# A change to a kernel

A Trainium2 kernel in Tile for eight cores. Each change is traced through the code before it is run; then its result is given, and at the end why.

## The inputs

From the reference program:

~~~python
kernel_name = 'mk_seq_postln_d1_jaxref_r8_49287e'
~~~

The reference program's inputs, by name, type and shape, before any split over the cores:

~~~text
L0_attn_hidden_states: bfloat16 [4, 512, 256]
L0_attn_w_qkv: bfloat16 [768, 256]
L0_attn_w_o: bfloat16 [256, 256]
L0_ffn_router_w: bfloat16 [256, 16]
L0_ffn_W1: bfloat16 [16, 256, 512]
L0_ffn_W2: bfloat16 [16, 512, 256]
~~~

## The kernel

This version passes the check below.

~~~python
import concourse.bass as bass
from concourse import mybir
AF = mybir.ActivationFunctionType
OP = mybir.AluOpType
BF = mybir.dt.bfloat16
F32 = mybir.dt.float32
AX = mybir.AxisListType
NH, NE, CAP, EPS = 16, 16, 64, 1e-5
def input_shard_spec():
    return {"L0_attn_hidden_states": (("core_a", "core_b"), None, None)}
def kernel(tc, ins, outs):
    nc = tc.nc
    x = ins["L0_attn_hidden_states"]
    wqkv, wo, rw = ins["L0_attn_w_qkv"], ins["L0_attn_w_o"], ins["L0_ffn_router_w"]
    W1, W2 = ins["L0_ffn_W1"], ins["L0_ffn_W2"]
    out = outs[0]
    PS = bass.MemoryType.PSUM
    from contextlib import ExitStack
    es = ExitStack()
    cst = es.enter_context(tc.tile_pool(name="cst", bufs=1))
    big = es.enter_context(tc.tile_pool(name="big", bufs=1))
    wk = es.enter_context(tc.tile_pool(name="wk", bufs=2))
    wq_sb = big.tile([128, 6, 256], BF, name="wq_sb")
    wq_v = wqkv.rearrange("(b p) h -> p b h", p=128)
    x_sb = big.tile([128, 4, 256], BF, name="x_sb")
    msk = cst.tile([128, 2], F32, name="msk")
    w1_sb = big.tile([128, NE, 2, 512], BF, name="w1_sb")
    w2_sb = big.tile([128, NE, 4, 256], BF, name="w2_sb")
    wo_sb = big.tile([128, 2, 256], BF, name="wo_sb")
    raug = cst.tile([128, 2, 17], BF, name="raug")
    nc.sync.dma_start(out=x_sb[:], in_=x[0].rearrange("(b p) h -> p b h", p=128))
    nc.scalar.dma_start(out=wq_sb[:, 0:4], in_=wq_v[:, 0:4])
    nc.sync.dma_start(out=wq_sb[:, 4:6], in_=wq_v[:, 4:6])
    nc.sync.dma_start(out=wo_sb[:], in_=wo.rearrange("(b p) h -> p b h", p=128))
    nc.sync.dma_start(out=raug[:, :, 0:16], in_=rw.rearrange("(b p) e -> p b e", p=128))
    for e0, e1 in ((0, 4), (4, 8), (8, 12), (12, 16)):
        nc.sync.dma_start(out=w1_sb[:, e0:e1], in_=W1[e0:e1].rearrange("e (b p) f -> p e b f", p=128))
    for e0, e1 in ((0, 4), (4, 8), (8, 12), (12, 14), (14, 16)):
        nc.sync.dma_start(out=w2_sb[:, e0:e1], in_=W2[e0:e1].rearrange("e (b p) f -> p e b f", p=128))
    hv = nc.vector.partition_id() % 2
    ha = nc.scalar.partition_id() % 2
    hp_ = nc.tensor.partition_id() % 2
    nc.scalar.preload_act_table(AF.Exp)
    warm = cst.tile([128, 512], BF, name="warm")
    nc.vector.memset(warm[:], 0.0)
    par = cst.tile([128, 2], F32, name="par")
    nc.vector.memset(par[:, 0:1], 0.0)
    nc.vector.memset(par[:, 1:2], 1.0)
    nc.vector.tensor_copy(msk[:, 0:1], par[:, bass.ds(hv, 1)])
    nc.vector.tensor_copy(msk[:, 1:2], par[:, bass.ds(1 - hv, 1)])
    ident = cst.tile([128, 128], BF, name="ident")
    nc.gpsimd.memset(ident[:], 1.0)
    nc.gpsimd.affine_select(out=ident[:], in_=ident[:], compare_op=OP.is_equal, fill=0.0, base=0,
                            pattern=[[-1, 128]], channel_multiplier=1)
    hmask = cst.tile([128, 8], F32, name="hmask")
    nc.gpsimd.memset(hmask[:], 0.25)
    nc.gpsimd.affine_select(out=hmask[:], in_=hmask[:], compare_op=OP.is_ge, fill=0.0, base=0,
                            pattern=[[-16, 8]], channel_multiplier=1)
    nc.gpsimd.affine_select(out=hmask[:], in_=hmask[:], compare_op=OP.is_ge, fill=0.0, base=15,
                            pattern=[[16, 8]], channel_multiplier=-1)
    causal = cst.tile([128, 128], BF, name="causal")
    nc.gpsimd.memset(causal[:], 1.0)
    nc.gpsimd.affine_select(out=causal[:], in_=causal[:], compare_op=OP.is_ge, fill=0.0, base=0,
                            pattern=[[1, 128]], channel_multiplier=-1)
    cbias = cst.tile([128, 4, 128], BF, name="cbias")
    nc.gpsimd.memset(cbias[:], 0.0)
    nc.gpsimd.affine_select(out=cbias[:], in_=cbias[:], compare_op=OP.is_ge, fill=-1e30, base=0,
                            pattern=[[0, 4], [1, 128]], channel_multiplier=-1)
    v_sb = big.tile([128, 4, NH, 17], BF, name="v_sb")
    nc.gpsimd.memset(v_sb[:, :, :, 16:17], 1.0)
    below = cst.tile([128, 128], BF, name="below")
    nc.gpsimd.memset(below[:], 1.0)
    nc.gpsimd.affine_select(out=below[:], in_=below[:], compare_op=OP.is_gt, fill=0.0, base=0,
                            pattern=[[1, 128]], channel_multiplier=-1)
    ones = cst.tile([128, 128], BF, name="ones")
    nc.gpsimd.memset(ones[:], 1.0)
    mhalf = cst.tile([128, 1], F32, name="mhalf")
    nc.gpsimd.memset(mhalf[:], -0.5)
    nc.gpsimd.memset(raug[:, :, 16:17], 1.0 / 256)
    slotno = cst.tile([128, CAP, NE], BF, name="slotno")
    nc.gpsimd.iota(slotno[:], pattern=[[1, CAP], [0, NE]], base=-256, channel_multiplier=0,
                   allow_small_or_imprecise_dtypes=True)
    wT = big.tile([128, 2, 768], BF, name="wT")
    xT = big.tile([128, 4, 2, 128], BF, name="xT")
    woM = big.tile([128, 2, 273], BF, name="woM")
    qm = big.tile([128, 2, 8, 256], BF, name="qm")
    qs = big.tile([128, 2, 256], BF, name="qs")
    kT = big.tile([128, 2, 512], BF, name="kT")
    v5 = big.tile([128, 2, NH * 17], BF, name="v5")
    csum = cst.tile([128, 16], F32, name="csum")
    at = big.tile([128, 2, 256], BF, name="at")
    atT = big.tile([128, 2, 2, 128], BF, name="atT")
    x1h = big.tile([128, 2, 256], BF, name="x1h")
    sel = big.tile([128, 2, CAP, NE], BF, name="sel")
    selw = big.tile([128, 2, CAP, NE], BF, name="selw")
    selT = big.tile([128, 2, 8, 128], BF, name="selT")
    xsT = big.tile([128, 2, NE, CAP], BF, name="xsT")
    hT = big.tile([128, NE, 4, CAP], BF, name="hT")
    y_sb = big.tile([128, 8, 256], BF, name="y_sb")
    fin = [big.tile([128, 256], BF, name=f"fin{a}") for a in range(2)]
    every = [big.tile([128, 8, 256], BF, name=f"every{a}") for a in range(2)]
    top = cst.tile([128, 2, NE], BF, name="top")
    ET = mybir.EngineType
    es.enter_context(tc.manual_schedule(engines={ET.PE, ET.Activation, ET.DVE, ET.Pool, ET.SP}))
    ps_es = ExitStack()
    ps = ps_es.enter_context(tc.tile_pool(name="ps", bufs=2, space=PS, reuse_waits="tile"))
    def bank(dt=F32, tag="m"):
        return ps.tile([128, 512 if dt == F32 else 1024], dt, name=tag, tag=tag)
    def double(dt=F32):
        return ps.tile([128, 1024 if dt == F32 else 2048], dt, name="sc", tag="sc")
    vcopy = nc.vector.tensor_copy
    acopy = nc.scalar.copy
    spare = bank(tag="o")
    def busy(n, cols=512):
        for _ in range(n):
            nc.tensor.matmul(spare[:, 0:cols], lhsT=warm[:, 0:128], rhs=warm[:, 0:cols])
    busy(6)
    spare_bf = bank(BF, tag="o")
    o_ps = [ps.tile([128, NH, 17], F32, name="o", tag="o") for i in range(2)]
    def chunks(ap):
        return ap.rearrange("p d (b c) -> p d b c", c=128)
    def transposes(tv, src, blks):
        tv = tv.rearrange("p (d b c) -> p d b c", d=2, b=len(blks))
        for i, b in enumerate(blks):
            for d in range(2):
                nc.tensor.transpose(tv[:, d, i, :], src[:, b, d * 128:(d + 1) * 128], ident[:])
        return tv
    tx = double(BF)
    for b in range(4):
        for d in range(2):
            c0 = (b * 2 + d) * 128
            nc.tensor.transpose(tx[:, c0:c0 + 128], x_sb[:, b, d * 128:(d + 1) * 128], ident[:])
    def slot(eng, s, off):
        eng(xT[:, s].rearrange("p d c -> p (d c)"), tx[:, bass.ds(off, 256)])
    slot(vcopy, 0, hv * 256)
    slot(vcopy, 1, 768 - hv * 256)
    slot(acopy, 2, 256 - ha * 256)
    slot(acopy, 3, 512 - ha * 512)
    tw = double(BF)
    vcopy(chunks(wT[:])[:, :, 0:3:2], transposes(tw[:, 0:512], wq_sb, [0, 2]))
    acopy(chunks(wT[:])[:, :, 1:4:2], transposes(tw[:, 1024:1536], wq_sb, [1, 3]))
    def project(t):
        qk = double()
        for d in range(2):
            nc.tensor.matmul(qk[:, 0:256], lhsT=wT[:, d, t * 128:(t + 1) * 128], rhs=xT[:, 0:2, d, :],
                             start=(d == 0), stop=(d == 1))
        for s0 in (0, 2):
            for d in range(2):
                nc.tensor.matmul(qk[:, 512 + s0 * 128:768 + s0 * 128],
                                 lhsT=wT[:, d, 256 + t * 128:256 + (t + 1) * 128], rhs=xT[:, s0:s0 + 2, d, :],
                                 start=(d == 0), stop=(d == 1))
        return qk
    def heads(t, js, eng):
        for j in js:
            eng.tensor_scalar(out=qm[:, t, j, :], in0=qs[:, t, :], scalar1=hmask[:, j:j + 1], scalar2=None,
                              op0=OP.mult)
    KB = {"AA": 0, "BA": 0, "BB": 128, "BC": 256, "55": 384}
    VB = {"AA": 0, "BA": 0, "BB": 1, "BC": 2}
    units = [("AA", 0), ("55", 0), ("AA", 1), ("55", 1), ("BB", 0), ("BA", 0), ("BC", 0), ("BB", 1), ("BA", 1),
             ("BC", 1)]
    started = [False, False]
    scs, pts = {}, {}
    def scores(u):
        kind, t = units[u]
        if u == 0:
            h0, h1 = bank(), bank()
            scs[u] = [h0[:], h1[:]]
            halves = scs[u]
        else:
            sc = double()
            scs[u] = [sc[:]]
            halves = [sc[:, 0:512], sc[:, 512:1024]]
        q0 = 128 - hp_ * 128 if kind == "55" else 0 if kind == "AA" else 128
        for g in range(2):
            nc.tensor.matmul(halves[g], lhsT=kT[:, t, KB[kind]:KB[kind] + 128],
                             rhs=qm[:, t, 4 * g:4 * g + 4, bass.ds(q0, 128)], start=True, stop=(kind != "AA"))
            if kind == "AA":
                nc.tensor.matmul(halves[g], lhsT=ident[:], rhs=cbias[:].rearrange("p j c -> p (j c)"),
                                 start=False, stop=True)
    def expo(u):
        pt = pts[u] = wk.tile([128, 8, 128], BF, name="pt", bufs=4)
        pf = pt[:].rearrange("p j c -> p (j c)")
        n = 1024 // len(scs[u])
        for i, piece in enumerate(scs[u]):
            nc.scalar.activation(pf[:, i * n:(i + 1) * n], piece, AF.Exp)
    def mask(u, eng):
        pt = pts[u]
        eng.tensor_tensor(out=pt[:], in0=pt[:], in1=causal[:, None, :].to_broadcast([128, 8, 128]), op=OP.mult)
    def pv(u, tiles=(0, 1)):
        kind, t = units[u]
        for a in tiles:
            if kind != "55" and a != (kind[0] == "B"):
                continue
            for j in range(8):
                hh = t * 8 + j
                v = v5[:, a, hh * 17:hh * 17 + 17] if kind == "55" else v_sb[:, VB[kind], hh, :]
                nc.tensor.matmul(o_ps[a][:, hh, :], lhsT=pts[u][:, j, :], rhs=v, start=not started[a],
                                 stop=(u == 3 + 6 * a), skip_group_check=True)
                started[a] = True
    qk0 = project(0)
    vcopy(qs[:, 0, :], qk0[:, 0:256])
    def ahead(t, j, qk):
        nc.scalar.mul(qm[:, t, j, :], qk[:, 0:256], hmask[:, j:j + 1])
    ahead(0, 4, qk0)
    ahead(0, 5, qk0)
    heads(0, range(4), nc.vector)
    acopy(kT[:, 0, 0:256], qk0[:, 512:768])
    qk1 = project(1)
    ahead(0, 6, qk0)
    ahead(0, 7, qk0)
    scores(0)
    acopy(kT[:, 0, 256:512], qk0[:, 768:1024])
    tv = transposes(spare_bf[:, 0:512], wq_sb, [4, 5])
    expo(0)
    vcopy(chunks(wT[:])[:, :, 4:6], tv)
    vcopy(qs[:, 1, :], qk1[:, 0:256])
    scores(1)
    expo(1)
    acopy(kT[:, 1, :], qk1[:, 512:1024])
    heads(1, range(8), nc.vector)
    vps = []
    for g in range(2):
        v_ps = bank()
        vps.append(v_ps)
        for i in range(2):
            for d in range(2):
                nc.tensor.matmul(v_ps[:, i * 256:(i + 1) * 256], lhsT=xT[:, 2 * g + i, d, :],
                                 rhs=wT[:, d, 512:768], start=(d == 0), stop=(d == 1))
    scores(2)
    expo(2)
    for g in range(2):
        vcopy(v_sb[:, 2 * g:2 * g + 2, :, 0:16], vps[g][:].rearrange("p (b h c) -> p b h c", b=2, h=NH))
    for i in range(2):
        nc.vector.tensor_scalar(out=v5[:, i, :], in0=v_sb[:, 3].rearrange("p h c -> p (h c)"),
                                scalar1=msk[:, i:i + 1], scalar2=None, op0=OP.mult)
    pv(0)
    scores(3)
    expo(3)
    pv(1)
    tv = transposes(bank(BF)[:, 0:512], wo_sb, [0, 1])
    vcopy(chunks(woM[:, :, 0:256]), tv)
    m_ps = bank()
    for t in range(2):
        for o in range(2):
            nc.tensor.matmul(m_ps[:, t * 17:(t + 1) * 17], lhsT=wo_sb[:, o, t * 128:(t + 1) * 128],
                             rhs=raug[:, o, :], start=(o == 0), stop=(o == 1))
    for o in range(2):
        nc.tensor.matmul(m_ps[:, 64:80], lhsT=ones[:], rhs=raug[:, o, 0:16], start=(o == 0), stop=(o == 1))
    vcopy(woM[:, :, 256:273], m_ps[:, 0:34].rearrange("p (t c) -> p t c", t=2))
    vcopy(csum[:], m_ps[:, 64:80])
    def stats(src):
        st = wk.tile([128, 6], F32, name="st")
        nc.vector.bn_stats(st[:], src)
        mv = wk.tile([128, 2], F32, name="mv")
        nc.vector.bn_aggr(mv[:], st[:])
        rstd = wk.tile([128, 1], F32, name="rstd", bufs=4)
        ve = wk.tile([128, 1], F32, name="ve")
        nc.vector.tensor_scalar_add(ve[:], mv[:, 1:2], EPS)
        nc.gpsimd.tensor_tensor(out=rstd[:], in0=ve[:], in1=mhalf[:], op=OP.pow)
        return mv, rstd
    def shift(mv, rstd):
        nb = wk.tile([128, 1], F32, name="nb", bufs=4)
        nc.vector.scalar_tensor_tensor(out=nb[:], in0=mv[:, 0:1], scalar=-1.0, in1=rstd[:], op0=OP.mult, op1=OP.mult)
        return nb
    def attn_out(a, t):
        rec = wk.tile([128, 8, 1], F32, name="rec")
        nc.vector.reciprocal(rec[:], o_ps[a][:, t * 8:t * 8 + 8, 16:17])
        nc.vector.tensor_tensor(out=at[:, a, t * 128:(t + 1) * 128].rearrange("p (h c) -> p h c", h=8),
                                in0=o_ps[a][:, t * 8:t * 8 + 8, 0:16], in1=rec[:].to_broadcast([128, 8, 16]),
                                op=OP.mult)
    def attn_turn(a, t):
        tp = bank(BF)
        nc.tensor.transpose(tp[:, 0:128], at[:, a, t * 128:(t + 1) * 128], ident[:])
        vcopy(atT[:, a, t, :], tp[:, 0:128])
    def base(a):
        mm = bank()
        blk = 3 - hp_ if a else hp_
        nc.tensor.matmul(mm[:, 0:256], lhsT=ident[:], rhs=x_sb[:, bass.ds(blk, 1), :], start=True, stop=False,
                         skip_group_check=True)
        for d in range(2):
            nc.tensor.matmul(mm[:, 256:273], lhsT=xT[:, a, d, :], rhs=raug[:, d, :], start=False, stop=False,
                             skip_group_check=True)
        return mm
    def oproj(a, t, mm):
        nc.tensor.matmul(mm[:, 0:273], lhsT=atT[:, a, t, :], rhs=woM[:, t, :], start=False, stop=(t == 1),
                         skip_group_check=True)
    def route(a, mm):
        lg = wk.tile([128, NE], F32, name="lg")
        v8 = wk.tile([128, 8], F32, name="v8")
        mv, rstd = stats(mm[:, 0:256])
        nc.vector.scalar_tensor_tensor(out=lg[:], in0=csum[:], scalar=mm[:, 272:273], in1=mm[:, 256:272],
                                       op0=OP.mult, op1=OP.subtract, reverse1=True)
        nc.vector.max(v8[:], lg[:])
        nc.vector.tensor_scalar(out=top[:, a, :], in0=lg[:], scalar1=v8[:, 1:2], scalar2=None, op0=OP.is_ge)
        rp = bank()
        if a:
            nc.tensor.matmul(rp[:, 0:16], lhsT=ones[:], rhs=top[:, 0, :], start=True, stop=False)
        nc.tensor.matmul(rp[:, 0:16], lhsT=below[:], rhs=top[:, a, :], start=(a == 0), stop=True)
        rr = wk.tile([128, NE], BF, name="rr")
        nc.vector.scalar_tensor_tensor(out=rr[:], in0=top[:, a, :], scalar=-256.0, in1=rp[:, 0:16],
                                       op0=OP.mult, op1=OP.add)
        return dict(lg=lg, v8=v8, rstd=rstd, mv=mv, rr=rr)
    def select(a, st, g):
        e = slice(g * 8, g * 8 + 8)
        nc.vector.tensor_tensor(out=sel[:, a, :, e], in0=slotno[:, :, e],
                                in1=st["rr"][:, None, e].to_broadcast([128, CAP, 8]), op=OP.is_equal)
    def normed(a, mm, st, eng):
        if eng is nc.scalar:
            nb = shift(st["mv"], st["rstd"])
            nc.scalar.activation(x1h[:, a, :], mm[:, 0:256], AF.Identity, bias=nb[:], scale=st["rstd"][:])
        else:
            nc.vector.tensor_scalar(out=x1h[:, a, :], in0=mm[:, 0:256], scalar1=st["mv"][:, 0:1],
                                    scalar2=st["rstd"][:], op0=OP.subtract, op1=OP.mult)
    def weigh(a, st):
        g = wk.tile([128, 2], F32, name="g")
        v8, lg = st["v8"], st["lg"]
        nc.vector.tensor_tensor(out=g[:, 0:1], in0=v8[:, 0:1], in1=v8[:, 1:2], op=OP.subtract)
        nc.vector.tensor_tensor(out=g[:, 0:1], in0=g[:, 0:1], in1=st["rstd"][:], op=OP.mult)
        nc.scalar.activation(g[:, 0:1], g[:, 0:1], AF.Tanh, scale=0.5)
        nc.vector.tensor_scalar(out=g[:, 1:2], in0=g[:, 0:1], scalar1=-0.5, scalar2=0.5, op0=OP.mult, op1=OP.add)
        wt = wk.tile([128, NE], F32, name="wt")
        nc.vector.tensor_scalar(out=wt[:], in0=lg[:], scalar1=v8[:, 0:1], scalar2=g[:, 0:1],
                                op0=OP.is_ge, op1=OP.mult)
        wb = wk.tile([128, NE], BF, name="wb")
        nc.vector.scalar_tensor_tensor(out=wb[:], in0=top[:, a, :], scalar=g[:, 1:2], in1=wt[:],
                                       op0=OP.mult, op1=OP.add)
        nc.vector.tensor_tensor(out=selw[:, a], in0=sel[:, a], in1=wb[:, None, :].to_broadcast([128, CAP, NE]),
                                op=OP.mult)
    def turn(a, tp):
        for pr in range(8):
            for i in range(2):
                nc.tensor.transpose(tp[i * 64:(i + 1) * 64, pr * 128:(pr + 1) * 128], selw[:, a, :, 2 * pr + i],
                                    ident[:])
        vcopy(selT[:, a].rearrange("p q t -> p (q t)"), tp[:])
    scores(4)
    pv(2)
    pv(3)
    expo(4)
    mmA = base(0)
    attn_out(0, 0)
    mask(4, nc.vector)
    attn_turn(0, 0)
    attn_out(0, 1)
    scores(5)
    attn_turn(0, 1)
    oproj(0, 0, mmA)
    oproj(0, 1, mmA)
    pv(4)
    expo(5)
    stA = route(0, mmA)
    scores(6)
    pv(5)
    expo(6)
    select(0, stA, 0)
    select(0, stA, 1)
    normed(0, mmA, stA, nc.vector)
    scores(7)
    expo(7)
    pv(6)
    mask(7, nc.vector)
    attn_out(1, 0)
    scores(8)
    expo(8)
    mmB = base(1)
    attn_turn(1, 0)
    oproj(1, 0, mmB)
    pv(7)
    weigh(0, stA)
    scores(9)
    expo(9)
    nc.scalar.preload_act_table(AF.Silu)
    pv(8)
    pv(9)
    attn_out(1, 1)
    spare = bank(tag="o")
    gp = [double() for g in range(2)]
    def gather(g, a):
        for d in range(2):
            nc.tensor.matmul(gp[g][:, d * 512:(d + 1) * 512], lhsT=x1h[:, a, d * 128:(d + 1) * 128],
                             rhs=sel[:, a, :, 8 * g:8 * g + 8].rearrange("p c e -> p e c"),
                             start=(a == 0), stop=(a == 1))
    attn_turn(1, 1)
    gather(0, 0)
    oproj(1, 1, mmB)
    gather(1, 0)
    busy(1)
    stB = route(1, mmB)
    turn(0, bank(BF))
    select(1, stB, 0)
    normed(1, mmB, stB, nc.scalar)
    select(1, stB, 1)
    busy(4)
    for g in range(2):
        gather(g, 1)
        for d in range(2):
            (acopy if d == 0 else vcopy)(xsT[:, d, 8 * g:8 * g + 8, :].rearrange("p e c -> p (e c)"),
                                         gp[g][:, d * 512:(d + 1) * 512])
    weigh(1, stB)
    ps_es.close()
    ps = es.enter_context(tc.tile_pool(name="ps2", bufs=8, space=PS, reuse_waits="tile"))
    def up(pr):
        hp = bank(tag="b")
        for i in range(2):
            e = pr * 2 + i
            for f in range(4):
                c0 = (i * 4 + f) * CAP
                for d in range(2):
                    nc.tensor.matmul(hp[:, c0:c0 + CAP], lhsT=w1_sb[:, e, d, f * 128:(f + 1) * 128],
                                     rhs=xsT[:, d, e, :], start=(d == 0), stop=(d == 1))
        nc.scalar.activation(hT[:, 2 * pr:2 * pr + 2].rearrange("p e f c -> p (e f c)"), hp[:], AF.Silu)
    def down(pr):
        yp = bank(tag="b")
        for f in range(4):
            for i in range(2):
                nc.tensor.matmul(yp[i * 64:(i + 1) * 64, 0:256],
                                 lhsT=hT[:, pr * 2 + i, f, :], rhs=w2_sb[:, pr * 2 + i, f, :],
                                 start=(f == 0), stop=(f == 3), skip_group_check=True)
        (vcopy if pr % 2 else acopy)(y_sb[:, pr, :], yp[:, 0:256])
    for pr in range(8):
        up(pr)
    turn(1, bank(BF, tag="b"))
    for pr in range(8):
        down(pr)
    cps = []
    for a in range(2):
        cp = bank(tag="b")
        cps.append(cp)
        nc.tensor.matmul(cp[:, 0:256], lhsT=ident[:], rhs=x1h[:, a, :], start=True, stop=False)
        for pr in range(8):
            nc.tensor.matmul(cp[:, 0:256], lhsT=selT[:, a, pr, :], rhs=y_sb[:, pr, :], start=False, stop=(pr == 7))
    ss = [stats(cps[a][:, 0:256]) for a in range(2)]
    for a in range(2):
        nb = shift(*ss[a])
        nc.scalar.activation(fin[a][:], cps[a][:, 0:256], AF.Identity, bias=nb[:], scale=ss[a][1][:])
    with tc.collective(replica_groups=[list(range(8))], shared_outs=[e[:] for e in every], sems=2) as cc:
        for a in range(2):
            n = cc.remote_dma_broadcast_einops(every[a][:], fin[a][:], remote_sem=cc.sems[a], repeat="R p f -> S p R f")
        for a in range(2):
            cc.wait_inc(cc.sems[a], n, acquire=[every[a][:]])
    for a in range(2):
        ev = every[a][:].rearrange("p (b h) f -> p b h f", h=2)
        for hh in range(2):
            blk = hh if a == 0 else 3 - hh
            eng = nc.sync if hh == 0 else nc.scalar
            eng.dma_start(out=out[:, blk * 128:(blk + 1) * 128, :].rearrange("b p f -> p b f"), in_=ev[:, :, hh, :])
    es.close()
~~~

## The check

Each version is built for the chip and then run in the instruction-level simulator with its race detector on. The run must end, and the outputs must be finite and agree with the reference within bounds. A version can fail by a data race, a semaphore race, a deadlock, NaN or inf, wrong values, a read of memory that it has not written, or a refusal by the build. The simulator fills memory that was never written with NaN and refuses most reads of bytes that still belong to an earlier tile. Tile gives a tile its slot at its first write; tiles of one tag take their slots in the order in which the code first writes them, while other ready work may be reordered; a deadlock over slots is found when the kernel is built. The race detector takes semaphore waits and drains, with what follows from them, as order. Queue order serves between TensorE's matmuls and transposes, except in the row-tile case below; on another engine it does not order a compute instruction's write after an earlier compute instruction's read, whatever the distance. It also counts as data races, when nothing orders them, two engines on one PSUM bank and 32-partition quadrant, reads included; two matmuls from different row tiles of one tiling mode into one bank and quadrant; and two Pool instructions in which different Q7 cores both read or both write the same 16 partitions, the cores being counted from each operand's start partition. A wait on an engine's compute instruction covers its earlier compute instructions. Most reads of SBUF or PSUM bytes last written under another tensor's name are refused, padding included.

## Change 1, to the kernel above

~~~diff
--- before.py
+++ after.py
@@ -76,6 +76,8 @@
     nc.gpsimd.memset(ones[:], 1.0)
     mhalf = cst.tile([128, 1], F32, name="mhalf")
     nc.gpsimd.memset(mhalf[:], -0.5)
+    eps = cst.tile([128, 1], F32, name="eps")
+    nc.gpsimd.memset(eps[:], EPS)
     nc.gpsimd.memset(raug[:, :, 16:17], 1.0 / 256)
     slotno = cst.tile([128, CAP, NE], BF, name="slotno")
     nc.gpsimd.iota(slotno[:], pattern=[[1, CAP], [0, NE]], base=-256, channel_multiplier=0,
@@ -101,22 +103,20 @@
     every = [big.tile([128, 8, 256], BF, name=f"every{a}") for a in range(2)]
     top = cst.tile([128, 2, NE], BF, name="top")
     ET = mybir.EngineType
-    es.enter_context(tc.manual_schedule(engines={ET.PE, ET.Activation, ET.DVE, ET.Pool, ET.SP}))
-    ps_es = ExitStack()
-    ps = ps_es.enter_context(tc.tile_pool(name="ps", bufs=2, space=PS, reuse_waits="tile"))
-    def bank(dt=F32, tag="m"):
-        return ps.tile([128, 512 if dt == F32 else 1024], dt, name=tag, tag=tag)
-    def double(dt=F32):
-        return ps.tile([128, 1024 if dt == F32 else 2048], dt, name="sc", tag="sc")
+    order = tc.manual_schedule(engines={ET.PE, ET.Activation, ET.DVE, ET.Pool, ET.SP})
+    es_m = ExitStack()
+    es_m.enter_context(order)
+    stack = ExitStack()
+    ps = stack.enter_context(tc.tile_pool(name="ps0", bufs=8, space=PS, reuse_waits="tile"))
+    def bank(dt=F32, tag="b", bufs=None):
+        return ps.tile([128, 512 if dt == F32 else 1024], dt, name=tag, tag=tag, bufs=bufs)
+    def double():
+        return ps.tile([128, 1024], F32, name="sc", tag="sc", bufs=2)
     vcopy = nc.vector.tensor_copy
     acopy = nc.scalar.copy
-    spare = bank(tag="o")
-    def busy(n, cols=512):
+    def busy(n, t, cols=512):
         for _ in range(n):
-            nc.tensor.matmul(spare[:, 0:cols], lhsT=warm[:, 0:128], rhs=warm[:, 0:cols])
-    busy(6)
-    spare_bf = bank(BF, tag="o")
-    o_ps = [ps.tile([128, NH, 17], F32, name="o", tag="o") for i in range(2)]
+            nc.tensor.matmul(t[:, 0:cols], lhsT=warm[:, 0:128], rhs=warm[:, 0:cols])
     def chunks(ap):
         return ap.rearrange("p d (b c) -> p d b c", c=128)
     def transposes(tv, src, blks):
@@ -125,31 +125,34 @@
             for d in range(2):
                 nc.tensor.transpose(tv[:, d, i, :], src[:, b, d * 128:(d + 1) * 128], ident[:])
         return tv
-    tx = double(BF)
+    busy(6, bank())
+    tx = bank(BF)
     for b in range(4):
         for d in range(2):
             c0 = (b * 2 + d) * 128
             nc.tensor.transpose(tx[:, c0:c0 + 128], x_sb[:, b, d * 128:(d + 1) * 128], ident[:])
+    tw0 = transposes(bank(BF)[:, 0:512], wq_sb, [0, 2])
+    tw1 = transposes(bank(BF)[:, 0:512], wq_sb, [1, 3])
     def slot(eng, s, off):
         eng(xT[:, s].rearrange("p d c -> p (d c)"), tx[:, bass.ds(off, 256)])
     slot(vcopy, 0, hv * 256)
     slot(vcopy, 1, 768 - hv * 256)
+    vcopy(chunks(wT[:])[:, :, 0:3:2], tw0)
     slot(acopy, 2, 256 - ha * 256)
     slot(acopy, 3, 512 - ha * 512)
-    tw = double(BF)
-    vcopy(chunks(wT[:])[:, :, 0:3:2], transposes(tw[:, 0:512], wq_sb, [0, 2]))
-    acopy(chunks(wT[:])[:, :, 1:4:2], transposes(tw[:, 1024:1536], wq_sb, [1, 3]))
-    def project(t):
-        qk = double()
-        for d in range(2):
-            nc.tensor.matmul(qk[:, 0:256], lhsT=wT[:, d, t * 128:(t + 1) * 128], rhs=xT[:, 0:2, d, :],
+    acopy(chunks(wT[:])[:, :, 1:4:2], tw1)
+    def q_project(t):
+        q = bank()
+        for d in range(2):
+            nc.tensor.matmul(q[:, 0:256], lhsT=wT[:, d, t * 128:(t + 1) * 128], rhs=xT[:, 0:2, d, :],
                              start=(d == 0), stop=(d == 1))
-        for s0 in (0, 2):
-            for d in range(2):
-                nc.tensor.matmul(qk[:, 512 + s0 * 128:768 + s0 * 128],
-                                 lhsT=wT[:, d, 256 + t * 128:256 + (t + 1) * 128], rhs=xT[:, s0:s0 + 2, d, :],
-                                 start=(d == 0), stop=(d == 1))
-        return qk
+        return q
+    def k_project(t, s0, n):
+        k = bank()
+        for d in range(2):
+            nc.tensor.matmul(k[:, 0:n * 128], lhsT=wT[:, d, 256 + t * 128:256 + (t + 1) * 128],
+                             rhs=xT[:, s0:s0 + n, d, :], start=(d == 0), stop=(d == 1))
+        return k
     def heads(t, js, eng):
         for j in js:
             eng.tensor_scalar(out=qm[:, t, j, :], in0=qs[:, t, :], scalar1=hmask[:, j:j + 1], scalar2=None,
@@ -178,7 +181,7 @@
                 nc.tensor.matmul(halves[g], lhsT=ident[:], rhs=cbias[:].rearrange("p j c -> p (j c)"),
                                  start=False, stop=True)
     def expo(u):
-        pt = pts[u] = wk.tile([128, 8, 128], BF, name="pt", bufs=4)
+        pt = pts[u] = wk.tile([128, 8, 128], BF, name="pt", bufs=5)
         pf = pt[:].rearrange("p j c -> p (j c)")
         n = 1024 // len(scs[u])
         for i, piece in enumerate(scs[u]):
@@ -197,27 +200,24 @@
                 nc.tensor.matmul(o_ps[a][:, hh, :], lhsT=pts[u][:, j, :], rhs=v, start=not started[a],
                                  stop=(u == 3 + 6 * a), skip_group_check=True)
                 started[a] = True
-    qk0 = project(0)
-    vcopy(qs[:, 0, :], qk0[:, 0:256])
-    def ahead(t, j, qk):
-        nc.scalar.mul(qm[:, t, j, :], qk[:, 0:256], hmask[:, j:j + 1])
-    ahead(0, 4, qk0)
-    ahead(0, 5, qk0)
-    heads(0, range(4), nc.vector)
-    acopy(kT[:, 0, 0:256], qk0[:, 512:768])
-    qk1 = project(1)
-    ahead(0, 6, qk0)
-    ahead(0, 7, qk0)
+    q0 = q_project(0)
+    vcopy(qs[:, 0, :], q0[:, 0:256])
+    ka = k_project(0, 0, 2)
+    acopy(kT[:, 0, 0:256], ka[:, 0:256])
+    kb = k_project(0, 2, 2)
+    q1 = q_project(1)
+    heads(0, range(6), nc.vector)
+    heads(0, (6, 7), nc.gpsimd)
+    tv = transposes(bank(BF)[:, 0:512], wq_sb, [4, 5])
     scores(0)
-    acopy(kT[:, 0, 256:512], qk0[:, 768:1024])
-    tv = transposes(spare_bf[:, 0:512], wq_sb, [4, 5])
+    acopy(kT[:, 0, 256:512], kb[:, 0:256])
+    k1 = k_project(1, 0, 4)
+    acopy(chunks(wT[:])[:, :, 4:6], tv)
     expo(0)
-    vcopy(chunks(wT[:])[:, :, 4:6], tv)
-    vcopy(qs[:, 1, :], qk1[:, 0:256])
-    scores(1)
-    expo(1)
-    acopy(kT[:, 1, :], qk1[:, 512:1024])
-    heads(1, range(8), nc.vector)
+    vcopy(qs[:, 1, :], q1[:, 0:256])
+    acopy(kT[:, 1, :], k1[:])
+    heads(1, range(5), nc.vector)
+    heads(1, (5, 6, 7), nc.gpsimd)
     vps = []
     for g in range(2):
         v_ps = bank()
@@ -226,20 +226,25 @@
             for d in range(2):
                 nc.tensor.matmul(v_ps[:, i * 256:(i + 1) * 256], lhsT=xT[:, 2 * g + i, d, :],
                                  rhs=wT[:, d, 512:768], start=(d == 0), stop=(d == 1))
-    scores(2)
-    expo(2)
     for g in range(2):
         vcopy(v_sb[:, 2 * g:2 * g + 2, :, 0:16], vps[g][:].rearrange("p (b h c) -> p b h c", b=2, h=NH))
+    stack.close()
+    ps = stack.enter_context(tc.tile_pool(name="ps1", bufs=2, space=PS, reuse_waits="tile"))
+    scores(1)
+    expo(1)
     for i in range(2):
         nc.vector.tensor_scalar(out=v5[:, i, :], in0=v_sb[:, 3].rearrange("p h c -> p (h c)"),
                                 scalar1=msk[:, i:i + 1], scalar2=None, op0=OP.mult)
+    scores(2)
+    expo(2)
+    o_ps = [ps.tile([128, NH, 17], F32, name="o", tag="o") for i in range(2)]
     pv(0)
     scores(3)
     expo(3)
     pv(1)
-    tv = transposes(bank(BF)[:, 0:512], wo_sb, [0, 1])
+    tv = transposes(bank(BF, "m")[:, 0:512], wo_sb, [0, 1])
     vcopy(chunks(woM[:, :, 0:256]), tv)
-    m_ps = bank()
+    m_ps = bank(tag="m")
     for t in range(2):
         for o in range(2):
             nc.tensor.matmul(m_ps[:, t * 17:(t + 1) * 17], lhsT=wo_sb[:, o, t * 128:(t + 1) * 128],
@@ -269,11 +274,11 @@
                                 in0=o_ps[a][:, t * 8:t * 8 + 8, 0:16], in1=rec[:].to_broadcast([128, 8, 16]),
                                 op=OP.mult)
     def attn_turn(a, t):
-        tp = bank(BF)
+        tp = bank(BF, "m")
         nc.tensor.transpose(tp[:, 0:128], at[:, a, t * 128:(t + 1) * 128], ident[:])
         vcopy(atT[:, a, t, :], tp[:, 0:128])
     def base(a):
-        mm = bank()
+        mm = bank(tag='m')
         blk = 3 - hp_ if a else hp_
         nc.tensor.matmul(mm[:, 0:256], lhsT=ident[:], rhs=x_sb[:, bass.ds(blk, 1), :], start=True, stop=False,
                          skip_group_check=True)
@@ -292,14 +297,17 @@
                                        op0=OP.mult, op1=OP.subtract, reverse1=True)
         nc.vector.max(v8[:], lg[:])
         nc.vector.tensor_scalar(out=top[:, a, :], in0=lg[:], scalar1=v8[:, 1:2], scalar2=None, op0=OP.is_ge)
-        rp = bank()
+        g = wk.tile([128, 2], F32, name="g")
+        nc.vector.tensor_tensor(out=g[:, 0:1], in0=v8[:, 0:1], in1=v8[:, 1:2], op=OP.subtract)
+        return dict(lg=lg, v8=v8, rstd=rstd, mv=mv, g=g)
+    def rank(a, st):
+        rp = bank(tag="b" if a else "m")
         if a:
             nc.tensor.matmul(rp[:, 0:16], lhsT=ones[:], rhs=top[:, 0, :], start=True, stop=False)
         nc.tensor.matmul(rp[:, 0:16], lhsT=below[:], rhs=top[:, a, :], start=(a == 0), stop=True)
-        rr = wk.tile([128, NE], BF, name="rr")
+        rr = st["rr"] = wk.tile([128, NE], BF, name="rr")
         nc.vector.scalar_tensor_tensor(out=rr[:], in0=top[:, a, :], scalar=-256.0, in1=rp[:, 0:16],
                                        op0=OP.mult, op1=OP.add)
-        return dict(lg=lg, v8=v8, rstd=rstd, mv=mv, rr=rr)
     def select(a, st, g):
         e = slice(g * 8, g * 8 + 8)
         nc.vector.tensor_tensor(out=sel[:, a, :, e], in0=slotno[:, :, e],
@@ -312,9 +320,7 @@
             nc.vector.tensor_scalar(out=x1h[:, a, :], in0=mm[:, 0:256], scalar1=st["mv"][:, 0:1],
                                     scalar2=st["rstd"][:], op0=OP.subtract, op1=OP.mult)
     def weigh(a, st):
-        g = wk.tile([128, 2], F32, name="g")
-        v8, lg = st["v8"], st["lg"]
-        nc.vector.tensor_tensor(out=g[:, 0:1], in0=v8[:, 0:1], in1=v8[:, 1:2], op=OP.subtract)
+        g, v8, lg = st["g"], st["v8"], st["lg"]
         nc.vector.tensor_tensor(out=g[:, 0:1], in0=g[:, 0:1], in1=st["rstd"][:], op=OP.mult)
         nc.scalar.activation(g[:, 0:1], g[:, 0:1], AF.Tanh, scale=0.5)
         nc.vector.tensor_scalar(out=g[:, 1:2], in0=g[:, 0:1], scalar1=-0.5, scalar2=0.5, op0=OP.mult, op1=OP.add)
@@ -326,80 +332,79 @@
                                        op0=OP.mult, op1=OP.add)
         nc.vector.tensor_tensor(out=selw[:, a], in0=sel[:, a], in1=wb[:, None, :].to_broadcast([128, CAP, NE]),
                                 op=OP.mult)
-    def turn(a, tp):
+    def turn(a, tp, eng):
         for pr in range(8):
             for i in range(2):
                 nc.tensor.transpose(tp[i * 64:(i + 1) * 64, pr * 128:(pr + 1) * 128], selw[:, a, :, 2 * pr + i],
                                     ident[:])
-        vcopy(selT[:, a].rearrange("p q t -> p (q t)"), tp[:])
+        eng(selT[:, a].rearrange("p q t -> p (q t)"), tp[:])
     scores(4)
+    attn_out(0, 0)
     pv(2)
     pv(3)
     expo(4)
+    attn_out(0, 1)
+    mask(4, nc.vector)
+    scores(5)
+    attn_turn(0, 0)
+    attn_turn(0, 1)
+    expo(5)
     mmA = base(0)
-    attn_out(0, 0)
-    mask(4, nc.vector)
-    attn_turn(0, 0)
-    attn_out(0, 1)
-    scores(5)
-    attn_turn(0, 1)
     oproj(0, 0, mmA)
     oproj(0, 1, mmA)
     pv(4)
-    expo(5)
+    scores(6)
+    expo(6)
     stA = route(0, mmA)
-    scores(6)
     pv(5)
-    expo(6)
+    scores(7)
+    expo(7)
+    rank(0, stA)
     select(0, stA, 0)
     select(0, stA, 1)
+    mask(7, nc.vector)
     normed(0, mmA, stA, nc.vector)
-    scores(7)
-    expo(7)
     pv(6)
-    mask(7, nc.vector)
-    attn_out(1, 0)
     scores(8)
     expo(8)
+    attn_out(1, 0)
     mmB = base(1)
+    pv(7)
+    scores(9)
+    weigh(0, stA)
+    expo(9)
+    nc.scalar.preload_act_table(AF.Silu)
     attn_turn(1, 0)
     oproj(1, 0, mmB)
-    pv(7)
-    weigh(0, stA)
-    scores(9)
-    expo(9)
-    nc.scalar.preload_act_table(AF.Silu)
     pv(8)
     pv(9)
     attn_out(1, 1)
-    spare = bank(tag="o")
-    gp = [double() for g in range(2)]
+    attn_turn(1, 1)
+    oproj(1, 1, mmB)
+    stB = route(1, mmB)
+    stack.close()
+    ps = stack.enter_context(tc.tile_pool(name="ps2", bufs=8, space=PS, reuse_waits="tile"))
+    gp = [bank() for g in range(4)]
     def gather(g, a):
         for d in range(2):
-            nc.tensor.matmul(gp[g][:, d * 512:(d + 1) * 512], lhsT=x1h[:, a, d * 128:(d + 1) * 128],
+            nc.tensor.matmul(gp[2 * g + d][:], lhsT=x1h[:, a, d * 128:(d + 1) * 128],
                              rhs=sel[:, a, :, 8 * g:8 * g + 8].rearrange("p c e -> p e c"),
                              start=(a == 0), stop=(a == 1))
-    attn_turn(1, 1)
     gather(0, 0)
-    oproj(1, 1, mmB)
+    rank(1, stB)
     gather(1, 0)
-    busy(1)
-    stB = route(1, mmB)
-    turn(0, bank(BF))
     select(1, stB, 0)
     normed(1, mmB, stB, nc.scalar)
     select(1, stB, 1)
-    busy(4)
+    turn(0, bank(BF), acopy)
     for g in range(2):
         gather(g, 1)
         for d in range(2):
             (acopy if d == 0 else vcopy)(xsT[:, d, 8 * g:8 * g + 8, :].rearrange("p e c -> p (e c)"),
-                                         gp[g][:, d * 512:(d + 1) * 512])
+                                         gp[2 * g + d][:])
     weigh(1, stB)
-    ps_es.close()
-    ps = es.enter_context(tc.tile_pool(name="ps2", bufs=8, space=PS, reuse_waits="tile"))
     def up(pr):
-        hp = bank(tag="b")
+        hp = bank()
         for i in range(2):
             e = pr * 2 + i
             for f in range(4):
@@ -409,7 +414,7 @@
                                      rhs=xsT[:, d, e, :], start=(d == 0), stop=(d == 1))
         nc.scalar.activation(hT[:, 2 * pr:2 * pr + 2].rearrange("p e f c -> p (e f c)"), hp[:], AF.Silu)
     def down(pr):
-        yp = bank(tag="b")
+        yp = bank()
         for f in range(4):
             for i in range(2):
                 nc.tensor.matmul(yp[i * 64:(i + 1) * 64, 0:256],
@@ -418,20 +423,26 @@
         (vcopy if pr % 2 else acopy)(y_sb[:, pr, :], yp[:, 0:256])
     for pr in range(8):
         up(pr)
-    turn(1, bank(BF, tag="b"))
+    turn(1, bank(BF), vcopy)
+    nc.scalar.preload_act_table(AF.Sqrt)
     for pr in range(8):
         down(pr)
-    cps = []
+    mvs = []
     for a in range(2):
-        cp = bank(tag="b")
-        cps.append(cp)
+        cp = bank()
         nc.tensor.matmul(cp[:, 0:256], lhsT=ident[:], rhs=x1h[:, a, :], start=True, stop=False)
         for pr in range(8):
             nc.tensor.matmul(cp[:, 0:256], lhsT=selT[:, a, pr, :], rhs=y_sb[:, pr, :], start=False, stop=(pr == 7))
-    ss = [stats(cps[a][:, 0:256]) for a in range(2)]
-    for a in range(2):
-        nb = shift(*ss[a])
-        nc.scalar.activation(fin[a][:], cps[a][:, 0:256], AF.Identity, bias=nb[:], scale=ss[a][1][:])
+        st = wk.tile([128, 6], F32, name="st")
+        nc.vector.bn_stats(st[:], cp[:, 0:256])
+        mv = wk.tile([128, 2], F32, name="mv")
+        nc.vector.bn_aggr(mv[:], st[:])
+        sd = wk.tile([128, 2], F32, name="sd")
+        nc.scalar.activation(sd[:, 0:1], mv[:, 1:2], AF.Sqrt, bias=eps[:])
+        nc.vector.reciprocal(sd[:, 1:2], sd[:, 0:1])
+        nc.vector.tensor_scalar(out=fin[a][:], in0=cp[:, 0:256], scalar1=mv[:, 0:1], scalar2=sd[:, 1:2],
+                                op0=OP.subtract, op1=OP.mult)
+    es_m.close()
     with tc.collective(replica_groups=[list(range(8))], shared_outs=[e[:] for e in every], sems=2) as cc:
         for a in range(2):
             n = cc.remote_dma_broadcast_einops(every[a][:], fin[a][:], remote_sem=cc.sems[a], repeat="R p f -> S p R f")
@@ -443,4 +454,5 @@
             blk = hh if a == 0 else 3 - hh
             eng = nc.sync if hh == 0 else nc.scalar
             eng.dma_start(out=out[:, blk * 128:(blk + 1) * 128, :].rearrange("b p f -> p b f"), in_=ev[:, :, hh, :])
+    stack.close()
     es.close()
~~~

### Trace

**Step 1. The hunks in order.**
- `eps`: new [128,1] F32 constant in `cst`, set by Pool.
- Schedule and PSUM: `order` sits in `es_m`. Pool `ps0` has 8 bufs under tag `b`, and `double()` has tag `sc`, 2 bufs. `spare` and the early `o_ps` go.
- `tx`, `tw0`, `tw1` become single banks; `project` splits into `q_project` and `k_project`.
- `pt` goes from 4 to 5 bufs.
- `heads` is shared between DVE and Pool, and `ahead` goes.
- `ps0` closes after the `v_sb` copies. `ps1` opens with tags `sc`, `o`, `m`.
- `route` splits into `route` and `rank`; `g` is allocated in `route`.
- The unit sequence is reordered. `ps1` closes after `route(1, mmB)`, and `ps2` opens with 8 bufs of `b`; `gp` is four banks.
- `turn` takes a copy engine.
- The tail uses `AF.Sqrt`, `reciprocal` and a DVE `tensor_scalar`. `es_m.close()` comes before the collective.

**Step 2. `ps0` slots.** First writes under `b` in order are: busy 1, `tx` 2, `tw0` 3, `tw1` 4, `q0` 5, `ka` 6, `kb` 7, `q1` 8, `tv` 9, `h0` 10, `h1` 11, `k1` 12, `v_ps` 13 and 14. Tile 9 can reuse the busy bank, which nobody reads. Tiles 10 to 14 reuse `tx`, `tw0`, `tw1`, `q0`, `ka`, whose readers all stand earlier: the slot copies, the `wT` copies, `vcopy(qs[:, 0, :], ...)` and `acopy(kT[:, 0, 0:256], ...)`. None of those readers waits on a later PE instruction, so no slot cycle appears.

**Step 3. Do DVE and ACT collide on `tx`?** Eight transposes fill columns 0 to 1023 in bf16, exactly 2 KiB. Both engines read that one bank. The Trainium skill's PSUM page counts read against read as a collision. Both accesses go through one tile, and Tile serializes two engines on one bank within a tensor. Closed.

**Step 4. Projection values.** `0:3:2` fills chunks 0 and 2 from weight blocks 0 and 2; `1:4:2` fills 1 and 3. Thus q uses chunks 0 and 1, k uses 2 and 3, and v uses 4 and 5. `k_project(1, 0, 4)` writes 512 F32 columns, one full bank. `scores(1)` reads `kT[:, 0, 384:512]`, written by the `kb` copy before it. Every column read is covered.

**Step 5. Pool heads.** `heads(0, (6, 7), nc.gpsimd)` reads `qs` and `hmask` and writes `qm`, all SBUF at partition 0. PSUM is not involved. Each Q7 core stays on its own 16 partitions, and j slices differ from DVE's. For t=1, 0..4 and 5..7 cover all eight.

**Step 6. `ps1` space and leftovers.** `sc` is 2 × 2 banks, `o` 2, `m` 2: eight banks. Does any `bank()` there fall to the default `b`? `attn_turn`, `base`, `wo` and `m_ps` say `m`, and `rank(0)` selects `"m"`. No ninth bank. All `ps0` tiles have their last reads before `stack.close()`: `expo(0)`, the slot copies and the `wT`, `qs`, `kT` and `v_sb` copies.

**Step 7. `m` slots.** The order is `wo`, `m_ps`, turn 00, turn 01, `mmA`, `rp`, `mmB`, turn 10, turn 11. While `mmA` lives only `rp` needs another slot. Base(1) can take the slot freed by `rr`; turn 10 takes the one freed by `normed(0)` or vice versa. Turn 11 takes turn 10's after its `atT` copy. Strict rotation would give turn 11 the slot of `mmB`, but the earlier code already held `mmA` across turn 00 and turn 01 in a two-slot tag, and Tile allocates from a free pool. No deadlock.

**Step 8. `sc` and `pt`.** `scores(3)` needs `expo(1)`, `scores(5)` needs `expo(3)`, `scores(9)` needs `expo(7)`; each is earlier. Five `pt` slots: `expo(5)` reuses unit 0's, freed by `pv(0)`. Fine.

**Step 9. Is `attn_out(0, 0)` too early before `pv(2)`?** Heads 0..7 of tile 0 get units 0 and 1 only. `pv(0)` and `pv(1)` precede. `pv(2)` writes columns for heads 8..15, and only the first matmul of tile 0 has start, so no bits are cleared under it. PE writes and DVE reads of that bank are serialized. `attn_out(0, 1)` follows `pv(3)`; `attn_out(1, 0)` follows units 1, 4, 5, 6; `attn_out(1, 1)` follows unit 9. `mask(4)` and `mask(7)` precede their `pv`. Values hold.

**Step 10. `rank` and `g`.** `rank(0)` writes `st["rr"]` before `select(0, ...)`; `rank(1)` before `select(1, ...)`. `g` has two slots for two tiles.

**Step 11. `mmB` after its pool closes.** `stack.close()` follows `route(1, mmB)`, yet `normed(1, mmB, stB, nc.scalar)` reads `mm[:, 0:256]` later. Does a `ps2` tile overwrite it, or wait for it in a cycle? A cycle would need `gp[0]`, `gp[1]` or `rp` in its bank. Then `gather(0, 0)` or `rank(1)` would wait for `normed(1)`, whose `shift` on DVE follows `select(1, stB, 0)`, which needs `rr` from `rank(1)`.

With tags laid out in first-write order, `sc` takes banks 0–3, `o` 4–5, `m` 6–7. In `ps2`, `gp` takes 0–3, `rp` 4, `turn(0)` 5, `up(0)` 6, `up(1)` 7. So the bank of `mmB` goes to an `up`. Up needs `xsT`, which needs `gather(g, 1)`, which needs `x1h[:, 1]` written by `normed(1)`. The read is ordered before that write by dataflow, even without a release. The release of a tile depends on all its accessors, and `reuse_waits="tile"` is set. The layout and whether the builder accepts the late read are not shown; this is the residual risk.

**Step 12. `ps2` later slots.** `gp` 4, `rp`, `turn(0)`, then `up(0)`, `up(1)` fill eight; `up(2)` can reuse the bank of `rp`, read for `rr`. `turn(1)`, `down` and `cp` reuse banks whose copies are earlier. `turn(0)` reads `selw` from `weigh(0)`, long before.

**Step 13. Tail.** `eps` is written by Pool under its own name. `sd[:, 0:1]` is written before `reciprocal` reads it, and column 1 before `tensor_scalar`. That instruction has one PSUM tensor and two F32 SBUF scalars. The result is (x − mean)/sqrt(var + eps), as before. `fin` is complete before the broadcast through tracked accesses. Closing the manual order before the collective removes no dependency.

**Step 14. Space.** Growth is one `pt` slot of 2048 bytes and a few small tiles. The large weights take 64 KiB and the rest well under 100 KiB, far from the limit.

**Step 15. Weighing.** No certain fault was found. The riskiest access is the read of `mmB` after `stack.close()`; it is closed by `xsT` depending on `x1h[:, 1]` before any `up` reaches that bank. Should it fail, a deadlock over the bank is likeliest. The forecast is a pass with moderate confidence.

Verdict before the run: it passes the check (chance of passing: 62 in 100).

### Result

The version deadlocked.

~~~text
concourse.bass_interp.DeadlockException: Deadlock detected!
Core 0, ins I-539, BassTilePoolBoundary (release boundary of pool ps1) from kernel.py::385 deadlocked waiting for instruction I-559, InstActivation from kernel.py::318 to complete in instruction I-539
Core 0, ins I-539, BassTilePoolBoundary (release boundary of pool ps1) from kernel.py::385 deadlocked waiting for instruction I-981, BassTileRelease from test.py::544 to start in instruction I-539
Core 0, ins I-540, BassTilePoolBoundary (alloc boundary of pool ps2) from kernel.py::386 deadlocked waiting for instruction I-539, BassTilePoolBoundary (release boundary of pool ps1) from kernel.py::385 to start in instruction I-540
Core 0, ins I-547, InstMatmult from kernel.py::390 deadlocked waiting for instruction I-540, BassTilePoolBoundary (alloc boundary of pool ps2) from kernel.py::386 to complete in instruction I-547
Core 0, ins I-548, InstMatmult from kernel.py::390 deadlocked waiting for instruction I-540, BassTilePoolBoundary (alloc boundary of pool ps2) from kernel.py::386 to complete in instruction I-548
Core 0, ins I-548, InstMatmult from kernel.py::390 deadlocked waiting for instruction I-547, InstMatmult from kernel.py::390 to start in instruction I-548
Core 0, ins I-550, InstMatmult from kernel.py::306 deadlocked waiting for instruction I-540, BassTilePoolBoundary (alloc boundary of pool ps2) from kernel.py::386 to complete in instruction I-550
Core 0, ins I-550, InstMatmult from kernel.py::306 deadlocked waiting for instruction I-548, InstMatmult from kernel.py::390 to start in instruction I-550
Core 0, ins I-551, InstMatmult from kernel.py::307 deadlocked waiting for instruction I-540, BassTilePoolBoundary 
~~~

## Trying a fix

I-539, the release boundary of `ps1`, waits for I-559, the Activation in `normed`, and for release I-981, likely `mmB`'s. The change moved the second `stack.close()` ahead of `normed(1, mmB, stB, nc.scalar)`, the only remaining reader of a `ps1` tile. I-540, the boundary of `ps2`, waits for I-539; the gather matmuls I-547 and I-548 and the rank matmul I-550 wait for I-540. The later `normed` stands behind `select(1, stB, 0)`, whose `rr` needs `rank(1)`, closing a cycle. Step 11 weighed only bank reuse and missed this whole-pool boundary. The message is cut at I-551. The read must precede the close; moving `normed` supplies that and keeps the four `gp` banks together with `rank(1)` in `ps2`. No tile of `ps0` is read after its close.

~~~diff
--- before.py
+++ after.py
@@ -383,4 +383,5 @@
     oproj(1, 1, mmB)
     stB = route(1, mmB)
+    normed(1, mmB, stB, nc.scalar)
     stack.close()
     ps = stack.enter_context(tc.tile_pool(name="ps2", bufs=8, space=PS, reuse_waits="tile"))
@@ -395,5 +396,4 @@
     gather(1, 0)
     select(1, stB, 0)
-    normed(1, mmB, stB, nc.scalar)
     select(1, stB, 1)
     turn(0, bank(BF), acopy)
~~~

`normed(1)` needs only `mmB`, `mv` and `rstd`, all ready after `route(1, mmB)`, so the `ps1` boundary no longer waits on `ps2` work. No tile or byte is added, and `x1h[:, 1]` is still written before its gather. Risks are faults the deadlock hid: the `m` slots while `mmB` lives, the late `ps2` close after the manual order ends, and the new Sqrt tail. None shows a cycle or wrong value in the code. Chance of passing: 84 in 100.

The patched version passed the check.

The run confirms that moving `normed(1, mmB, stB, nc.scalar)` ahead of the close removes the deadlock and that nothing behind it fails the check; it was not run on a chip. The patch cures the fault. "The read must precede the close" is stricter than the cycle asks: a read after the close is safe from it as long as neither its data nor the manual engine order makes it wait for work in `ps2`, so placing `normed` after the close but ahead of `rank(1, stB)` would also break this cycle; that was not tried. Moving `rank(1, stB)` and `select(1, stB, 0)` up too, with `rp` under `m`, is another, untried place.

## Why change 1 failed

A pool's release boundary waits for every access to every tile of that pool, and the alloc boundary of the next pool opened over that space waits for it, whichever bank a new tile would get; the message gives both waits. Before the change, `ps_es.close()` stood after `normed(1, ...)`, and `gp` and `rp` were tiles of the same open pool, so no boundary lay between them and the reader of `mmB`.

On a chip. The build stops while the instructions are being ordered, so no program exists and nothing reaches a chip.

The trace in hindsight. Step 11 found the right read and even the links `normed(1)` → `select(1, stB, 0)` → `rr` → `rank(1)`, then dismissed them: "A cycle would need `gp[0]`, `gp[1]` or `rp` in its bank." It assumed release per bank and invented a bank layout, in which `rp` comes fifth although `rank(1, stB)` first writes it after `gp[0]` and `gp[1]` and before `gp[2]` and `gp[3]`. Closing the pool with a live tile, then opening the next pool with all eight banks, was the printed sign. `reuse_waits="tile"` was taken as support without showing that it narrows a boundary. Step 15 repeats the error where it calls the late read closed by the dependence of `xsT` on `x1h[:, 1]`, although it rightly names a deadlock as the likeliest failure.

Step 7 holds: turn 11 takes the slot that turn 10 leaves after its `atT` copy. The passing kernel's `mmA` outlives turns 00 and 01 in a two-slot tag, which strict rotation would not allow, and the patched version holds `mmB` across turns 10 and 11 in the two slots of `m`. Step 2 holds too: tiles 9 to 14 reuse the busy bank, `tx`, `tw0`, `tw1`, `q0` and `ka`.

To carry over. When a change moves a PSUM pool's close earlier, list every later read of its tiles; if such a read depends, through data or the manual engine order, on a first write in the next pool opened over that space, the two pool boundaries deadlock.
